# A change to a kernel

A Trainium2 kernel in raw Bass. Each change is traced through the code before it is run; then its result is given, and at the end why.

## The inputs

The reference program's inputs, by name, type and shape:

~~~text
x: float32 [8, 256, 256]
ctx_768: float32 [8, 256, 192]
g_xattn: float32 [2]
g_ffn: float32 [2]
L0_xattn_q_w: float32 [256, 256]
L0_xattn_q_b: float32 [256]
L0_xattn_kv_w: float32 [192, 512]
L0_xattn_kv_b: float32 [512]
L0_xattn_proj_w: float32 [256, 256]
L0_xattn_proj_b: float32 [256]
L0_ffn_gate_w: float32 [8, 256]
L0_ffn_correction_bias: float32 [8]
L0_ffn_Wg: float32 [8, 256, 128]
L0_ffn_Wu: float32 [8, 256, 128]
L0_ffn_Wd: float32 [8, 128, 256]
L0_ffn_Wg_s: float32 [256, 128]
L0_ffn_Wu_s: float32 [256, 128]
L0_ffn_Wd_s: float32 [128, 256]
L1_xattn_Wq: float32 [256, 256]
L1_xattn_bq: float32 [256]
L1_xattn_Wk: float32 [192, 256]
L1_xattn_bk: float32 [256]
L1_xattn_Wv: float32 [192, 256]
L1_xattn_bv: float32 [256]
L1_xattn_Wo: float32 [256, 256]
L1_xattn_bo: float32 [256]
L1_ffn_Wr: float32 [256, 8]
L1_ffn_br: float32 [8]
L1_ffn_W1: float32 [8, 256, 1024]
L1_ffn_b1: float32 [8, 1024]
L1_ffn_W2: float32 [8, 1024, 256]
L1_ffn_b2: float32 [8, 256]
~~~

## The kernel

This version passes the check below. Parts that the changes do not touch are left out, as marked.

~~~python
from collections import defaultdict, namedtuple
from contextlib import ExitStack
import concourse.bass as bass
from concourse import mybir
F32 = mybir.dt.float32
F32R = mybir.dt.float32r
I32 = mybir.dt.int32
BF16 = mybir.dt.bfloat16
U32 = mybir.dt.uint32
ALU = mybir.AluOpType
ACT = mybir.ActivationFunctionType
AX = mybir.AxisListType.X
P = 128
LOG_P = 7
NB, S, D = 8, 256, 256
CTX = 192
H, HD = 16, 16
# ... lines 18 to 21 left out
NG, TKG, TOPK0 = 4, 2, 4
E1, H1, TOPK1 = 8, 1024, 2
JH = H1 // P
SLOTS = 256
BT = SLOTS // P
BLOCKS = NB * S * TOPK1 // SLOTS + E1 - 1
COLS = BLOCKS * BT
PICKS = TOPK1 * NT
WIDE = D + E1
CLAMP = 10000.0
EPS = 1e-5
QSCALE = HD ** -0.5
NEG_INF = -1e9
PARTS = 3
FULL = PARTS * HD
ROWS = FULL + 2
HALF = 64
# ... lines 39 to 45 stand in the diff
EXPERTS0_STEP = 20
FINISH_STEP = 5
KEPT_FROM = 4
def layer_of(u):
    return u // NB
def batch_of(u):
    return u % NB
def base(u):
    return LEAD + PAIRS * u
def make_plan():
    at = defaultdict(list)
    for u in range(UNITS):
        g = 2 * base(u)
# ... lines 59 to 72 stand in the diff
        at[e + 19].append(("turn_values", 2 * u + 1))
        at[e + 21].append(("attn_turn", u))
        at[e + 23].append(("project", u))
    at[2 * base(0)].append(("out_bias", 0))
    at[2 * base(2)].append(("gate_turn", 0))
    g = 2 * base(NB)
    at[g].append(("out_bias", 1))
    at[g + 6].append(("mean_v", 0))
# ... lines 81 to 87 stand in the diff
        at[e + 6].append(("route0", b))
        at[e + 8].append(("groups0", b))
        at[e + 9].append(("ranks0", b))
        at[e + 10].append(("weights0", b))
        for n in range(N0):
            at[e + 7 + EXPERTS0_STEP * n // N0].append(("gate_up", N0 * b + n))
            at[e + 12 + EXPERTS0_STEP * n // N0].append(("down0", N0 * b + n))
    g = 2 * base(UNITS - 1)
    at[g - 20].append(("load_alternative", 0))
    at[g - 13].append(("any_nan", 0))
    at[g - 11].append(("spread_nan", 0))
# ... lines 99 to 105 stand in the diff
        at[g + 2].append(("stats", ("finish", b)))
        at[g + 4].append(("normal", ("finish", b)))
        at[g + 6].append(("turn", ("finish", b)))
        at[g + 8].append(("logits1", b))
        at[g + 9].append(("soft1", b))
        at[max(g + 10, 2 * base(UNITS) + 1 + b)].append(("count1", b))
        at[g + 11].append(("weights1", b))
        if b == NB - 1:
            at[g + 12].append(("tables", 0))
        at[g + 13].append(("bias_turn", b))
        at[g + 15].append(("bias1", b))
    return at
PLAN = make_plan()
SLOTS_IN_ALL = max(PLAN) // 2 + 3
NORMS = [n for g in sorted(PLAN) for stage, n in PLAN[g] if stage == "stats"]
NORM_NO = {n: i for i, n in enumerate(NORMS)}
XN_NO = {n: i for i, n in enumerate(n for n in NORMS if n[0] != "finish")}
SPLITS = {}
SEMAPHORES = """const ident_ready gates_in gates_ready x_in0 x_in1 x_in2 x_in3 x_in4 x_in5 x_in6 x_in7 ctx_in0 ctx_in1 attn_w_in0 attn_w_in1 wq_ready ffn0_in
router_in pad_out ones_filled ctx_turned ctxT_ready ctxT_out ctxT_in0 ctxT_in1 ctxT_in2
# ... lines 126 to 128 left out
lower_in0 lower_in1 qk2_done clip_done exp_done pv_done taken values_turned recip_done normal_done attn_turned
# ... lines 130 to 135 left out
xs_hi xs_lo own_chain own_ready up_mm relu_done h_hi h_lo down_mm y_ready added""".split()
# ... lines 137 to 152 left out
def share_banks():
    bank_of, uses = {}, []
    for g in sorted(PLAN):
        for stage, n in PLAN[g]:
            if stage in ("load", "stack", "stats", "normal", "take", "groups0", "ranks0", "weights0", "any_nan",
                         "reload", "load_alternative", "pick_z", "soft1", "count1", "weights1", "tables") or (stage == "ctx" and layer_of(n)):
                continue
            i = len(uses)
            bank_of[stage, n] = (i % 3, bank_release(*uses[i - 3]) if i >= 3 else None)
            uses.append((stage, n))
    return bank_of
BANK_OF = share_banks()
def build(nc, a, out):
    es = ExitStack()
    first = ExitStack()
    sem = Semaphores(*[es.enter_context(nc.semaphore(name)) for name in SEMAPHORES])
    by_name = dict(zip(SEMAPHORES, sem))
    def sb(name, shape, dt=F32):
        return es.enter_context(nc.sbuf_tensor(name, shape, dt))
    def sba(name, shape, dt=F32):
        return first.enter_context(nc.sbuf_tensor(name, shape, dt))
    qk_dram = [nc.dram_tensor(f"qk_{l}", (NB, 4, D, S), F32).ap() for l in range(2)]
    max_dram = [nc.dram_tensor(f"max_{l}", (NB, 3 * H * TT, P), F32).ap() for l in range(2)]
    ctxT_dram = nc.dram_tensor("ctx_t", (NB, 2, CROWS, S), F32).ap()
    z_dram = nc.dram_tensor("z_rows", (NB, S, D), F32).ap()
    zalt_dram = nc.dram_tensor("zalt_rows", (NB, D), F32).ap()
    xn1_dram = nc.dram_tensor("rows1", (NB * S + P, WIDE), F32).ap()
    by_query = es.enter_context(nc.psum_tensor("by_query", [P, 2, 512], F32))
    by_key = es.enter_context(nc.psum_tensor("by_key", [P, 2, 512], F32))
    value_bank = es.enter_context(nc.psum_tensor("value_bank", [P, 512], F32))
    banks = [es.enter_context(nc.psum_tensor(f"bank{i}", [P, 512], F32)) for i in range(3)]
    up_bank = [by_query[:, 0, :], by_query[:, 1, :], by_key[:, 0, :], by_key[:, 1, :]]
    turn_bank, down_bank = [value_bank, banks[0]], [banks[1], banks[2]]
    x = sb("x", [P, NT, D])
    ident = sb("ident", [P, P])
    ones = sb("ones", [P, P])
    tg = sb("tg", [P, 4])
    zero_row = sb("zero_row", [P, WIDE])
    g_raw = sb("g_raw", [P, 4])
    minus_half = sb("minus_half", [P, TT])
    before = sb("before", [P, 8, 8])
    after = sb("after", [P, 8, 8])
    keep_row = sb("keep_row", [P, 1], I32)
    mask = sb("mask", [P, NT, E1], BF16)
    picks = sb("picks", [P, TOPK1, NT, E1])
    tri = sb("tri", [P, P], BF16)
    ones_bf = sb("ones_bf", [P, P], BF16)
    steps = sb("steps", [P, E1, NB * S // SLOTS])
    block_no = sb("block_no", [P, BLOCKS, E1])
    column_row = sb("column_row", [P, COLS])
    place_row = sb("place_row", [P, P])
    expert_row = sb("expert_row", [P, E1])
    part_no = sb("part_no", [P, 1])
    spare_row = sb("spare_row", [P, 1])
    tile_start = sb("tile_start", [P, TOPK1 * NT])
    row_no = sb("row_no", [P, 1])
    b2 = sb("b2", [E1, D])
    wq = [sba(f"wq{l}", [P, KC, D]) for l in range(2)]
    wkv = [sba(f"wkv{l}", [CROWS, 2, 2 * D]) for l in range(2)]
    stack_q = [sba(f"stack_q{i}", [P, PAIRS, S], F32R) for i in range(SETS)]
    stack_k = [sba(f"stack_k{i}", [P, PAIRS, S], F32R) for i in range(SETS)]
    norm_small = [(sba(f"stats{i}", [P, TT, 6]), sba(f"moments{i}", [P, TT, 2]), sba(f"rstd{i}", [P, 6, TT]))
                  for i in range(3)]
    ctx_tok = [sba(f"ctx_tok{i}", [P, TT, CTX]) for i in range(2)]
    wo = [sba(f"wo{l}", [P, KC, D]) for l in range(2)]
    qkb = [sba(f"qkb{l}", [P, 2, KC]) for l in range(2)]
    vb = [sba(f"vb{l}", [P, KC]) for l in range(2)]
    ob = [sba(f"ob{l}", [P, D]) for l in range(2)]
    w_gate0 = sba("w_gate0", [P, KC, N0, I0])
    w_up0 = sba("w_up0", [P, KC, N0, I0])
    w_down0 = sba("w_down0", [P, N0, D])
    gate_wT = sba("gate_wT", [P, KC, E0])
    corr = sba("corr", [P, E0])
    values = [sba(f"values{i}", [P, 2, H, 2 * HD]) for i in range(2)]
    xn = [sba(f"xn{i}", [P, TT, D]) for i in range(2)]
    xnT = [sba(f"xnT{i}", [P, KC, S]) for i in range(3)]
    ctxT = [sba(f"ctxT{i}", [CROWS, 2, S]) for i in range(3)]
    split = [(sba(f"hi{i}", [P, KC, S], F32R), sba(f"lo{i}", [P, KC, S], F32R)) for i in range(2)]
    rowmax = [sba(f"rowmax{i}", [P, H, TT]) for i in range(2)]
    shift = sba("shift", [P, 3, H * TT])
# ... lines 233 to 239 stand in the diff
    attnT = sba("attnT", [P, KC, S])
    summed = sba("summed", [P, TT, D])
    nan_sum = sba("nan_sum", [P, NB, 2, KC])
    ctx_sum = sba("ctx_sum", [CROWS, 2, NB])
    wT = sba("wT", [E1, TT * P])
    hidden0 = [sba(f"hidden0_{i}", [P, S]) for i in range(6)]
    act_gate = [sba(f"act_gate{i}", [P, S]) for i in range(2)]
    act_t = [sba(f"act_t{i}", [P, S]) for i in range(2)]
    rt = sba("rt", [P, 12, TT, 8])
    pairs = sba("pairs", [P, 2, TT, 8, 8])
    expert_cols = [sba(f"expert_cols{i}", [P, TT, N0]) for i in range(2)]
    flag = sba("flag", [P, 4])
    gate_rows = hidden0[2][0:E0, :]
    vm, zalt = (ctx_tok[i][0:NB, :, :].rearrange("p t c -> p (t c)")[:, 0:D] for i in range(2))
    vmT = sba("vmT", [P, KC, NB])
    route1 = [sba(f"route1_{i}", [P, 8, TT, E1]) for i in range(2)]
    wr = sba("wr", [P, KC, E1])
    br = sba("br", [P, E1])
    def in_place_of(t, i, width):
        dims = "p a b c -> p (a b c)" if len(t.shape) == 4 else "p a b -> p (a b)"
        flat = t[(slice(None),) * len(t.shape)].rearrange(dims)
        return flat[:, i * TT * width:(i + 1) * TT * width].rearrange("p (t d) -> p t d", t=TT)
    wide_rows = [in_place_of(w_gate0, i, WIDE) for i in range(4)]
# ... lines 263 to 267 left out
    over = sb("over", [P, E1, NB * S // SLOTS])
# ... lines 269 to 275 left out
    in_tile = sb("in_tile", [P, PICKS, COLS])
    in_tile_no = sb("in_tile_no", [P, PICKS, 2, COLS], BF16)
# ... lines 278 to 283 left out
    tok = sb("tok", [P, 3, COLS])
    token_i = sb("token_i", [P, COLS], I32)
# ... lines 286 to 289 left out
    xs_in = [sb(f"xs_in{i}", [P, BT, WIDE]) for i in range(4)]
# ... lines 291 to 293 left out
    own = [sb(f"own{i}", [P, 2, BT, E1]) for i in range(4)]
# ... lines 295 to 305 left out
    def x_tiles(b):
        return x[:, TT * b:TT * b + TT, :]
    def turned_of(norm):
        kind, n = norm
        return xnT[{"query": 0, "ffn0": 1 + n % 2, "finish": n % 3}[kind]]
    def x_ready(engine, kind, n):
        if kind == "query" and n < NB:
            engine.wait_ge(x_in[n], 16)
        elif kind == "query":
            engine.wait_ge(sem.x_acc, N0 * (n - NB + 1))
        elif kind == "ffn0":
            engine.wait_ge(sem.x0_ready, n + 1)
        else:
            engine.wait_ge(sem.x_final, n + 1)
    def everything_is_stored(engine):
        engine.wait_ge(sem.counted, NB)
        engine.wait_ge(sem.weights1_done, NB)
        engine.wait_ge(sem.exp1_done, NB)
        for stored in rows_out:
            engine.wait_ge(stored, 32)
        engine.wait_ge(sem.pad_out, 32)
    block = es.enter_context(nc.Block())
    @block.sync
    def _(sp):
        def load_x(b):
            sp.dma_start(x_tiles(b), a["x"][b].rearrange("(t p) d -> p t d", p=P)).then_inc(x_in[b], 16)
        def load_ctx(b):
            if b >= 2:
                sp.wait_ge(sem.ctx_turned, b - 1)
            sp.dma_start(ctx_tok[b % 2][:, :, :], a["ctx_768"][b].rearrange("(t p) d -> p t d", p=P)).then_inc(
                ctx_in[b % 2], 16)
        def load_attention_weights(l):
            if l == 0:
                q_w, q_b, o_w, o_b = a["L0_xattn_q_w"], a["L0_xattn_q_b"], a["L0_xattn_proj_w"], a["L0_xattn_proj_b"]
                k_w, v_w = a["L0_xattn_kv_w"][:, 0:D], a["L0_xattn_kv_w"][:, D:2 * D]
                k_b, v_b = a["L0_xattn_kv_b"][0:D], a["L0_xattn_kv_b"][D:2 * D]
            else:
                q_w, q_b, o_w, o_b = a["L1_xattn_Wq"], a["L1_xattn_bq"], a["L1_xattn_Wo"], a["L1_xattn_bo"]
                k_w, v_w, k_b, v_b = a["L1_xattn_Wk"], a["L1_xattn_Wv"], a["L1_xattn_bk"], a["L1_xattn_bv"]
            for dst, src in (
                (wq[l][:, :, :], q_w.rearrange("(k p) n -> p k n", p=P)),
# ... lines 347 to 350 left out
            ):
                sp.dma_start(dst, src).then_inc(attn_w_in[l], 16)
            for dst, col in ((qkb[l][:, 0, :], q_b), (qkb[l][:, 1, :], k_b), (vb[l][:, :], v_b)):
                sp.dma_start(dst, col.rearrange("(k p) -> p k", p=P),
                             allow_slow_non_contiguous=True).then_inc(attn_w_in[l], 16)
        def load_experts0():
            sp.dma_start(gate_rows, a["L0_ffn_gate_w"]).then_inc(sem.ffn0_in, 16)
            sp.dma_start(corr[:, :], a["L0_ffn_correction_bias"].partition_broadcast(P)).then_inc(sem.ffn0_in, 16)
            for k in range(KC):
                rows = slice(k * P, k * P + P)
                for t, w, shared in ((w_gate0, a["L0_ffn_Wg"], a["L0_ffn_Wg_s"]), (w_up0, a["L0_ffn_Wu"], a["L0_ffn_Wu_s"])):
                    sp.dma_start(t[:, k, 0:E0, :], w[:, rows, :].rearrange("e p i -> p e i")).then_inc(sem.ffn0_in, 16)
                    sp.dma_start(t[:, k, E0, :], shared[rows, :]).then_inc(sem.ffn0_in, 16)
            sp.dma_start(w_down0[:, 0:E0, :], a["L0_ffn_Wd"].rearrange("e i d -> i e d")).then_inc(sem.ffn0_in, 16)
            sp.dma_start(w_down0[:, E0, :], a["L0_ffn_Wd_s"]).then_inc(sem.ffn0_in, 16)
        def load_router():
            sp.dma_start(wr[:, :, :], a["L1_ffn_Wr"].rearrange("(k p) e -> p k e", p=P)).then_inc(sem.router_in, 16)
            sp.dma_start(br[:, :], a["L1_ffn_br"].partition_broadcast(P)).then_inc(sem.router_in, 16)
            sp.dma_start(b2[:, :], a["L1_ffn_b2"]).then_inc(sem.b2_in, 16)
            sp.dma_start(xn1_dram[NB * S:NB * S + P, :], zero_row[:, :]).then_inc(sem.pad_out, 16)
            sp.dma_start(out[NB * S:NB * S + P, :], zero_row[:, 0:D]).then_inc(sem.pad_out, 16)
        def context(u):
            if layer_of(u) == 0:
                sp.wait_ge(sem.ctxT_ready, u + 1)
                sp.dma_start(ctxT_dram[u].rearrange("k p s -> p k s"), ctxT[u % 3][:, :, :]).then_inc(sem.ctxT_out, 16)
        def reload_context(u):
            sp.wait_ge(sem.ctxT_out, 16 * NB)
            sp.wait_ge(sem.v_mm, u - 2)
            sp.dma_start(ctxT[u % 3][:, :, :], ctxT_dram[batch_of(u)].rearrange("k p s -> p k s")).then_inc(
                ctxT_in[u % 3], 16)
        def load(u):
            if layer_of(u):
                reload_context(u)
            if u == 0:
                load_attention_weights(0)
            if u + 1 < NB:
                load_x(u + 1)
                load_ctx(u + 1)
            if u == 2:
                load_experts0()
# ... lines 391 to 411 left out
        def load_stacks(u):
            l, b, i = layer_of(u), batch_of(u), u % SETS
            sp.wait_ge(sem.ones_filled, min(u + 1, SETS))
            if u >= SETS:
                sp.wait_ge(sem.qk2_done, PAIRS * (u - SETS + 1))
            sp.wait_ge(sem.k_out, 32 * (u + 1))
            for blk in range(PARTS):
                src = qk_dram[l][b, 2 + blk % 2].rearrange("(h two d) s -> two d h s", two=2, d=HD)
                for side in range(2):
                    o = HALF * side + blk * HD
                    sp.dma_start(stack_k[i][o:o + HD, :, :].bitcast(F32), src[side]).then_inc(k_in[i], 16)
            sp.wait_ge(sem.q_out, 32 * (u + 1))
            for blk in range(PARTS):
                src = qk_dram[l][b, blk // 2].rearrange("(h two d) s -> two d h s", two=2, d=HD)
                for side in range(2):
                    o = HALF * side + blk * HD
                    sp.dma_start(stack_q[i][o:o + HD, :, :].bitcast(F32), src[side]).then_inc(q_in[i], 16)
        def place_shift(u):
# ... lines 430 to 433 left out
            src = max_dram[l][b, 0:2 * H * TT].rearrange("(j h two t) q -> two j h (t q)", j=2, two=2, t=TT)
            for side in range(2):
                o = HALF * side + FULL
                sp.dma_start(stack_q[u % SETS][o:o + 2, :, :].bitcast(F32), src[side]).then_inc(sem.shift_in, 16)
# ... lines 438 to 440 left out
        def load_lower(u, p):
            b = batch_of(u)
            j = PAIRS * b + p
# ... lines 444 to 486 left out
        def store_rows(b):
            sp.wait_ge(sem.weights1_done, b + 1)
            sp.dma_start(xn1_dram[b * S:b * S + S, :].rearrange("(t p) d -> p t d", p=P),
# ... lines 490 to 497 left out
        for g in range(SLOTS_IN_ALL):
            u, p = divmod(g - base(0) - LAG, PAIRS)
            if NB <= u < UNITS and 1 <= p < PAIRS - 1:
# ... lines 501 to 509 left out
        sp.wait_ge(sem.added, 16 * COLS)
    @block.tensor
    def _(pe):
# ... lines 513 to 542 left out
        def vprod(u):
            l, c = layer_of(u), ctxT[u % 3]
            bank = open_bank("vprod", u)
            for kt in range(2):
                for k in range(2):
                    mm = pe.matmul(bank[:, kt * D:kt * D + D], c[:, k, kt * P:kt * P + P], wkv[l][:, k, D:2 * D],
# ... lines 549 to 557 left out
        def turn(norm):
            kind, n = norm
            src = wide_rows[n % 4] if kind == "finish" else xn[XN_NO[norm] % 2]
            bank = open_bank("turn", norm)
            pe.wait_ge(sem.norm_done, NORM_NO[norm] + 1)
            for k in range(KC):
                for t in range(TT):
                    o = k * S + t * P
                    tr = pe.transpose(bank[:, o:o + P], src[:, t, k * P:k * P + P], ident[:, :])
            tr.then_inc(sem.turned, 1)
        def qprod(u):
            l, no = layer_of(u), NORM_NO["query", u]
            bank = open_bank("qprod", u)
            pe.wait_ge(sem.xnT_ready, no + 1)
            for mt in range(KC):
                for k in range(KC):
                    mm = pe.matmul(bank[:, mt * S:mt * S + S], wq[l][:, k, mt * P:mt * P + P], turned_of(("query", u))[:, k, :],
                                   start=k == 0, stop=k == 1)
            mm.then_inc(sem.q_mm, 1)
        def scores_by_query(u, p):
            i, sq, sk = PAIRS * u + p, stack_q[u % SETS], stack_k[u % SETS]
# ... lines 579 to 583 left out
            for t in range(TT):
                for side in range(2):
                    rows = slice(HALF * side, HALF * side + FULL)
# ... lines 587 to 594 left out
        def scores_by_key(u, p):
            i, sq, sk = PAIRS * u + p, stack_q[u % SETS], stack_k[u % SETS]
            if p == 0:
                pe.wait_ge(sem.shift_in, 32 * (u + 1))
            if i > PAIRS * NB:
                pe.wait_ge(sem.clip_done, i - PAIRS * NB)
            elif i:
                pe.wait_ge(sem.exp_done, i)
            for kt in range(2):
                for side in range(2):
                    rows = slice(HALF * side, HALF * side + ROWS)
                    mm = pe.matmul(by_key[:, side, kt * S:kt * S + S], sk[rows, p, kt * P:kt * P + P], sq[rows, p, :],
                                   start=True, stop=True)
            mm.then_inc(sem.qk2_done, 1)
        def weigh_values(u, j):
            i = PAIRS * u + 2 * j
            if j == 0:
                pe.wait_ge(sem.v_ready, u + 1)
            if j % 2 == 0 and (u or j):
                pe.wait_ge(sem.taken, 2 * u + j // 2)
            pe.wait_ge(sem.exp_done, i + 2)
            o = (j % 2) * S
# ... lines 617 to 623 stand in the diff
            pe.wait_ge(sem.taken, p + 1)
            for t in range(TT):
                for c in range(2):
                    o = (t * 2 + c) * P
                    tr = pe.transpose(bank[:, o:o + P], weighted[:, c, t * P:t * P + P], ident[:, :])
            tr.then_inc(sem.values_turned, 1)
        def attn_turn(u):
            bank = open_bank("attn_turn", u)
            pe.wait_ge(sem.normal_done, 2 * u + 2)
            for k in range(KC):
                for t in range(TT):
                    o = k * S + t * P
                    tr = pe.transpose(bank[:, o:o + P], attn[:, t, k * P:k * P + P], ident[:, :])
            tr.then_inc(sem.attn_turned, 1)
        def project(u):
            bank = open_bank("project", u)
            pe.wait_ge(sem.attnT_ready, u + 1)
# ... lines 641 to 661 left out
        def gate_up(i):
            b, n = divmod(i, N0)
# ... lines 664 to 712 left out
        def count1(b):
            counts = by_query[:, 0, :]
            if b == 0:
                pe.wait_ge(sem.max_done, PAIRS * UNITS)
# ... lines 717 to 728 left out
        def bias_turn(b):
            bank = open_bank("bias_turn", b)
            pe.wait_ge(sem.weights1_done, b + 1)
            for t in range(TT):
                tr = pe.transpose(bank[0:E1, t * P:t * P + P], wide_rows[b % 4][:, t, D:WIDE], ident[:, :])
# ... lines 734 to 739 left out
                mm = pe.matmul(bank[:, t * D:t * D + D], wT[:, t * P:t * P + P], b2[:, :], start=True, stop=True)
            mm.then_inc(sem.bias1_mm, 1)
        stages = {"ctx": ctx, "kprod": kprod, "vprod": vprod, "turn": turn, "qprod": qprod, "out_bias": out_bias,
                  "mean_v": mean_v, "bias_turn": bias_turn, "bias1": bias1,
                  "shift_turn": shift_turn, "turn_values": turn_values, "attn_turn": attn_turn, "project": project,
                  "gate_turn": gate_turn, "route0": route0, "gate_up": gate_up, "down0": down0,
                  "spread_nan": spread_nan, "mean_turn": mean_turn, "mean_project": mean_project,
                  "logits1": logits1, "count1": count1}
        pe.wait_ge(sem.const, 1)
        for g in range(SLOTS_IN_ALL):
            v, q = divmod(g - base(0), PAIRS)
            if 0 <= v < UNITS:
                scores_by_query(v, q)
            for stage, n in PLAN[2 * g]:
                if stage in stages:
                    stages[stage](n)
# ... lines 756 to 762 stand in the diff
                if stage in stages:
                    stages[stage](n)
        pe.wait_ge(sem.tile_no, 2)
        for i in range(PICKS):
            if i % (PICKS // 4) == 0:
                pe.wait_ge(sem.at_place_ready, i // (PICKS // 4) + 1)
            mm = pe.matmul(down_bank[0][:, 0:2 * COLS], at_place[:, i, :], in_tile_no[:, i, :, :].rearrange("p a b -> p (a b)"),
                           start=i == 0, stop=i == PICKS - 1)
        mm.then_inc(sem.tokens_mm, 1)
        pe.wait_ge(sem.x_done, NB)
        pe.wait_ge(sem.biases_in, 16)
        pe.wait_ge(sem.onehotT_ready, 1)
        for j in range(JH):
            mm = pe.matmul(down_bank[1][:, j * BLOCKS:j * BLOCKS + BLOCKS], b1[:, j * P:j * P + P], onehotT[0:E1, :],
                           start=True, stop=True)
        mm.then_inc(sem.b1_mm, 1)
        def turn_rows(i):
# ... lines 780 to 782 left out
            for k in range(KC):
                for t in range(BT):
# ... lines 785 to 803 left out
        def down(i):
            (hh, hl), (h2, l2), bank = hidden1[i % 2], w2_split[i % 2], down_bank[i % 2]
# ... lines 806 to 810 left out
            for j in range(JH):
                if j % 2 == 0:
                    pe.wait_ge(sem.h_lo, 4 * i + j // 2 + 1)
                for t in range(BT):
# ... lines 815 to 829 left out
    def _(ac):
# ... lines 831 to 860 left out
        def vprod(u):
            if u >= 2:
                ac.wait_ge(sem.pv_done, 4 * (u - 1))
# ... lines 864 to 877 left out
        def normal(norm):
            kind, n = norm
            no = NORM_NO[norm]
            r = norm_small[no % 3][2]
            if kind == "finish":
# ... lines 883 to 897 left out
        def turn(norm):
            no = NORM_NO[norm]
            kind, n = norm
            if kind == "query" and n:
                ac.wait_ge(sem.q_mm, n)
            elif kind == "ffn0" and n >= 2:
                ac.wait_ge(sem.gu_done, N0 * (n - 1))
            elif kind == "finish" and n >= 3:
                ac.wait_ge(sem.logits_mm, n - 2)
            elif kind == "finish":
                ac.wait_ge(sem.q_mm, UNITS)
                ac.wait_ge(sem.gu_done, N0 * NB)
            ac.wait_ge(sem.turned, no + 1)
            ac.activation(turned_of(norm)[:, :, :].rearrange("p k s -> p (k s)"), banks[BANK_OF["turn", norm][0]][:, :],
                          ACT.Copy).then_inc(sem.xnT_ready, 1)
        def shift_turn(u):
            if u:
                ac.wait_ge(sem.shift_out, 16 * u)
            ac.wait_ge(sem.shift_turned, u + 1)
            ac.activation(shiftT[:, :], banks[BANK_OF["shift_turn", u][0]][0:3 * H * TT, 0:P], ACT.Copy).then_inc(
# ... lines 918 to 932 stand in the diff
                ac.wait_ge(sem.values_turned, p)
            ac.wait_ge(sem.pv_done, 2 * (p + 1))
            ac.activation(weighted[:, :, :].rearrange("p g s -> p (g s)"), value_bank[:, :], ACT.Copy).then_inc(
                sem.taken, 1)
        def attn_turn(u):
            if u:
                ac.wait_ge(sem.wo_done, u)
            ac.wait_ge(sem.attn_turned, u + 1)
            ac.activation(attnT[:, :, :].rearrange("p k s -> p (k s)"), banks[BANK_OF["attn_turn", u][0]][:, :],
                          ACT.Copy).then_inc(sem.attnT_ready, 1)
        def gate_turn(_):
            ac.wait_ge(sem.gate_turned, 1)
            ac.activation(gate_wT[:, :, :].rearrange("p k e -> p (k e)"), banks[BANK_OF["gate_turn", 0][0]][:, 0:KC * E0],
                          ACT.Copy).then_inc(sem.gate_wT_ready, 1)
        def route0(b):
            if b:
                ac.wait_ge(sem.cw_ready, 2 * b)
            ac.wait_ge(sem.routed0, b + 1)
            ac.activation(rt[:, 0, :, :], banks[BANK_OF["route0", b][0]][:, 0:TT * E0].rearrange("p (t e) -> p t e", t=TT),
                          ACT.Exp, scale=-1.0).then_inc(sem.sig_exp, 1)
# ... lines 953 to 962 left out
        def soft1(b):
            ac.wait_ge(sem.soft_ready, b + 1)
            ac.activation(route1[b % 2][:, 3, :, :], route1[b % 2][:, 2, :, :], ACT.Exp).then_inc(sem.exp1_done, 1)
# ... lines 966 to 968 left out
        stages = {"ctx": ctx, "kprod": kprod, "qprod": qprod, "vprod": vprod, "mean_v": mean_v, "normal": normal,
                  "turn": turn, "shift_turn": shift_turn, "bias_turn": bias_turn, "take": take, "attn_turn": attn_turn, "gate_turn": gate_turn, "route0": route0, "gate_up": gate_up,
                  "mean_turn": mean_turn, "soft1": soft1}
        for g in range(SLOTS_IN_ALL):
# ... lines 973 to 975 left out
            u, p = divmod(g - base(0) - LAG, PAIRS)
# ... lines 977 to 982 left out
        ac.activation(b1_all[:, :, :].rearrange("p j b -> p (j b)"), down_bank[1][:, 0:JH * BLOCKS], ACT.Copy).then_inc(
# ... lines 984 to 1013 left out
        def weigh(i):
            ac.wait_ge(sem.own_ready, i + 1)
            if i >= 3:
                ac.wait_ge(sem.added, 16 * BT * (i - 2))
            ac.wait_ge(sem.down_mm, i + 1)
            for t in range(BT):
                op = ac.activation(ysb[i % 3][:, t, :], down_bank[i % 2][:, t * D:t * D + D], ACT.Copy,
# ... lines 1021 to 1039 left out
    def _(dv):
# ... lines 1041 to 1046 left out
        def stats(norm):
# ... lines 1048 to 1085 left out
        def maxima(u, p):
            i = PAIRS * u + p
# ... lines 1088 to 1092 left out
        def shifts(u):
            flat = rowmax[u % 2][:, :, :].rearrange("p h t -> p (h t)")
            dv.wait_ge(sem.max_done, PAIRS * (u + 1))
# ... lines 1096 to 1105 left out
        def clip(u, p):
            i = PAIRS * u + p
            j = i - PAIRS * NB
# ... lines 1109 to 1117 left out
        def turn_values(p):
            u, pair = divmod(p, 2)
# ... lines 1120 to 1214 left out
        def down0(i):
            b, n = divmod(i, N0)
# ... lines 1217 to 1229 left out
        def any_nan(_):
# ... lines 1231 to 1237 left out
            dv.tensor_tensor(flag[:, 1:2], flag[:, 0:1], flag[:, 0:1], ALU.is_equal).then_inc(sem.flag_ready, 1)
        def spread_nan(_):
# ... lines 1240 to 1243 left out
            dv.tensor_scalar(keep_row[:, :], zero_row[:, 0:1], flag[:, 2:3], None, ALU.add).then_inc(sem.keep_ready, 1)
# ... lines 1245 to 1267 left out
        def logits1(b):
            r1 = route1[b % 2]
            lg, tiles = r1[:, 0, :, :], slice(TT * b, TT * b + TT)
# ... lines 1271 to 1279 left out
            for r in range(TOPK1):
                link(dv.tensor_scalar(picks[:, r, tiles, :], r1[:, 1, :, :], float(r), None, ALU.is_equal))
# ... lines 1282 to 1290 left out
        def weights1(b):
            r1, tiles = route1[b % 2], slice(TT * b, TT * b + TT)
# ... lines 1293 to 1301 left out
            dv.tensor_tensor(wide_rows[b % 4][:, :, D:WIDE], r1[:, 4, :, :], mask[:, tiles, :], ALU.mult).then_inc(
# ... lines 1303 to 1306 left out
        def table(op):
            chain[0] += 1
            op.then_inc(sem.table_chain, 1)
        def tabled():
            dv.wait_ge(sem.table_chain, chain[0])
        def tables(_):
            dv.wait_ge(sem.counted, NB)
            table(dv.tensor_copy(c(0), by_query[:, 0, NT * E1:NT * E1 + E1]))
            tabled()
            table(dv.tensor_tensor(over[:, :, :], c(0).unsqueeze(2).broadcast_to([P, E1, NB * S // SLOTS]), steps[:, :, :],
                                   ALU.is_gt))
            tabled()
            table(dv.tensor_reduce(c(1), over[:, :, :], AX, ALU.add))
            tabled()
            table(dv.tensor_tensor(cum[:, :, :], before[:, :, :], c(1).unsqueeze(1).broadcast_to([P, E1, E1]), ALU.mult))
            tabled()
            table(dv.tensor_reduce(c(2), cum[:, :, :], AX, ALU.add))
            tabled()
            table(dv.tensor_scalar(c(4), c(2), float(SLOTS), None, ALU.mult))
            table(dv.tensor_tensor(c(3), c(2), c(1), ALU.add))
            tabled()
            table(dv.tensor_tensor(ended[:, :, :], block_no[:, :, :], c(3).unsqueeze(1).broadcast_to([P, BLOCKS, E1]),
                                   ALU.is_ge))
            tabled()
            table(dv.tensor_reduce(block_e[:, :], ended[:, :, :], AX, ALU.add))
            tabled()
            table(dv.tensor_scalar(block_e[:, :], block_e[:, :], E1 - 1.0, None, ALU.min))
            tabled()
            dv.tensor_copy(block_i[:, :], block_e[:, :]).then_inc(sem.block_ready, 1)
            dv.tensor_scalar(onehotT[:, :], block_e[:, :], part_no[:, 0:1], None, ALU.is_equal).then_inc(sem.onehotT_ready, 1)
            table(dv.tensor_tensor(slots_all[:, :, :], by_query[:, 0, 0:NT * E1].rearrange("p (t e) -> p t e", e=E1),
                                   c(4).unsqueeze(1).broadcast_to([P, NT, E1]), ALU.add))
            tabled()
            table(dv.tensor_tensor(slots_pick[:, :, :, :], picks[:, :, :, :],
                                   slots_all[:, :, :].unsqueeze(1).broadcast_to([P, TOPK1, NT, E1]), ALU.mult))
            tabled()
            table(dv.tensor_reduce(slot_f[:, :], slots_pick[:, :, :, :].rearrange("p r t e -> p (r t) e"), AX, ALU.add))
            tabled()
            table(dv.tensor_copy(slot_i[:, 0, :], slot_f[:, :]))
            tabled()
            table(dv.tensor_scalar(slot_i[:, 1, :], slot_i[:, 0, :], P - 1, None, ALU.bitwise_and))
            table(dv.tensor_scalar(slot_i[:, 2, :], slot_i[:, 0, :], LOG_P, None, ALU.logical_shift_right))
            tabled()
            table(dv.tensor_copy(place_tile[:, :, :], slot_i[:, 1:3, :]))
            tabled()
            dv.tensor_tensor(in_tile[:, :, :], place_tile[:, 1, :].unsqueeze(2).broadcast_to([P, PICKS, COLS]),
                             column_row[:, :].unsqueeze(1).broadcast_to([P, PICKS, COLS]), ALU.is_equal).then_inc(
                sem.in_tile_ready, 1)
            dv.wait_ge(sem.in_tile_ready, 1)
            dv.tensor_tensor(in_tile_no[:, :, 0, :], in_tile[:, :, :], tile_start[:, :].unsqueeze(2).broadcast_to(
                [P, PICKS, COLS]), ALU.mult).then_inc(sem.tile_no, 1)
            quarter = PICKS // 4
            for q in range(4):
                part = slice(q * quarter, (q + 1) * quarter)
                dv.tensor_tensor(at_place[:, part, :], place_tile[:, 0, part].unsqueeze(2).broadcast_to([P, quarter, P]),
                                 place_row[:, :].unsqueeze(1).broadcast_to([P, quarter, P]), ALU.is_equal).then_inc(
                    sem.at_place_ready, 1)
            table(dv.tensor_tensor(onehot[:, :, :], expert_row[:, :].unsqueeze(1).broadcast_to([P, BLOCKS, E1]),
                                   block_e[:, :].unsqueeze(2).broadcast_to([P, BLOCKS, E1]), ALU.is_equal))
# ... lines 1366 to 1376 left out
        stages = {"stats": stats, "kprod": kprod, "qprod": qprod, "out_bias": out_bias, "bias1": bias1,
# ... lines 1378 to 1380 left out
        for g in range(SLOTS_IN_ALL):
# ... lines 1382 to 1384 left out
            if g == base(0) - 2:
                for i in range(1, SETS):
                    fill_ones(i)
            v, q = divmod(g - base(0), PAIRS)
            if 0 <= v < UNITS:
                maxima(v, q)
                if q == PAIRS - 1:
                    shifts(v)
            for stage, n in PLAN[2 * g]:
                if stage in stages:
                    stages[stage](n)
            u, p = divmod(g - base(0) - LAG, PAIRS)
            if NB <= u < UNITS:
                clip(u, p)
            if g == base(NB) - 20:
                dv.wait_ge(attn_w_in[1], ATTN_W)
                dv.tensor_scalar(qkb[1][:, 0, :], qkb[1][:, 0, :], QSCALE, None, ALU.mult)
                dv.tensor_scalar(wq[1][:, :, :], wq[1][:, :, :], QSCALE, None, ALU.mult).then_inc(sem.wq_ready, 1)
        dv.wait_ge(sem.tokens_mm, 1)
        table(dv.tensor_scalar(tok[:, 0, :], down_bank[0][:, COLS:2 * COLS], 0.0, spare_row[:, 0:1], ALU.is_equal, ALU.mult))
        table(dv.tensor_copy(tok[:, 1, :], down_bank[0][:, 0:COLS]))
        tabled()
        table(dv.scalar_tensor_tensor(tok[:, 2, :], down_bank[0][:, COLS:2 * COLS], -1.0, tok[:, 1, :], ALU.add, ALU.add))
        tabled()
        dv.tensor_tensor(token_i[:, :], tok[:, 2, :], tok[:, 0, :], ALU.add).then_inc(sem.tokens_ready, 1)
        def split_w1(i):
            dv.wait_ge(sem.w1_hi, i + 1)
            dv.tensor_tensor(w1_split[i % 2][1][:, :, :], w1_raw[i % 2][:, :, :],
                             w1_split[i % 2][0][:, :, :].bitcast(F32), ALU.subtract).then_inc(sem.w1_lo, 1)
        def split_w2(i):
            dv.wait_ge(sem.w2_hi, i + 1)
            dv.tensor_tensor(w2_split[i % 2][1][:, :, :], w2_raw[i % 2][:, :, :],
                             w2_split[i % 2][0][:, :, :].bitcast(F32), ALU.subtract).then_inc(sem.w2_lo, 1)
        def split_rows(i):
            xh, xl = xs_split[i % 3]
            dv.wait_ge(sem.xs_hi, i + 1)
            dv.tensor_tensor(xl[:, :, :].rearrange("p k s -> p (k s)"), turn_bank[i % 2][:, :],
                             xh[:, :, :].rearrange("p k s -> p (k s)").bitcast(F32), ALU.subtract).then_inc(sem.xs_lo, 1)
            if i >= 4:
                dv.wait_ge(sem.y_ready, i - 3)
            dv.tensor_tensor(own[i % 4][:, 0, :, :], xs_in[i % 4][:, :, D:WIDE],
                             onehot[:, i:i + 1, :].broadcast_to([P, BT, E1]), ALU.mult).then_inc(sem.own_chain, 1)
            dv.wait_ge(sem.own_chain, i + 1)
            dv.tensor_reduce(own[i % 4][:, 1, :, 0], own[i % 4][:, 0, :, :], AX, ALU.add).then_inc(sem.own_ready, 1)
        def hidden(i):
# ... lines 1430 to 1432 left out
            for pair in range(JH // 2):
                n = 4 * i + pair
                part = slice(2 * pair, 2 * pair + 2)
# ... lines 1436 to 1457 left out
    def _(po):
        made = [0]
        def made_const(op):
            made[0] += 1
            op.then_inc(sem.ident_ready, 1)
            po.wait_ge(sem.ident_ready, made[0])
        def triangle(t, size, pattern, multiplier):
            made_const(po.memset(t, 1.0))
            made_const(po.affine_select(out=t, in_=t, compare_op=ALU.is_gt, fill=0.0, base=0, pattern=pattern,
                                        channel_multiplier=multiplier))
        made_const(po.memset(ident[:, :], 0.0))
        made_const(po.affine_select(out=ident[:, :], in_=ident[:, :], compare_op=ALU.not_equal, fill=1.0, base=0,
                                    pattern=[[-1, P]], channel_multiplier=1))
        made_const(po.memset(ones_bf[:, :], 1.0))
        made_const(po.memset(ones[:, :], 1.0))
        made_const(po.memset(zero_row[:, :], 0.0))
        made_const(po.memset(minus_half[:, :], -0.5))
        triangle(before[:, :, :], 8, [[1, 8], [-1, 8]], 0)
        triangle(after[:, :, :], 8, [[-1, 8], [1, 8]], 0)
        triangle(tri[:, :], P, [[1, P]], -1)
        for t, pattern, base, by_partition in (
            (steps[:, :, :], [[0, E1], [SLOTS, NB * S // SLOTS]], 0, 0),
            (block_no[:, :, :], [[1, BLOCKS], [0, E1]], 0, 0),
            (column_row[:, :], [[1, COLS]], 0, 0),
            (place_row[:, :], [[1, P]], 0, 0),
            (expert_row[:, :], [[1, E1]], 0, 0),
            (part_no[:, :], [[0, 1]], 0, 1),
            (spare_row[:, :], [[0, 1]], NB * S + 1, 1),
            (tile_start[:, :], [[0, TOPK1], [P, NT]], 0, 0),
        ):
            made_const(po.iota(t, pattern, base=base, channel_multiplier=by_partition, allow_small_or_imprecise_dtypes=True))
        po.iota(row_no[:, :], [[0, 1]], base=1, channel_multiplier=1,
                allow_small_or_imprecise_dtypes=True).then_inc(sem.const, 1)
        roots = [0]
        def chained(op):
            roots[0] += 1
            op.then_inc(sem.rstd_chain, 1)
            po.wait_ge(sem.rstd_chain, roots[0])
        def stats(norm):
            no = NORM_NO[norm]
            _, m, r = norm_small[no % 3]
            if no >= 3:
                po.wait_ge(sem.norm_done, no - 2)
            po.wait_ge(sem.moments, no + 1)
            po.tensor_scalar(r[:, 5, :], m[:, :, 0], -1.0, None, ALU.mult)
            chained(po.tensor_scalar(r[:, 0, :], m[:, :, 1], EPS, None, ALU.add))
            chained(po.tensor_tensor(r[:, 1, :], r[:, 0, :], minus_half[:, :], ALU.pow))
            chained(po.tensor_tensor(r[:, 2, :], r[:, 1, :], r[:, 1, :], ALU.mult))
            chained(po.tensor_tensor(r[:, 2, :], r[:, 2, :], r[:, 0, :], ALU.mult))
            chained(po.tensor_scalar(r[:, 2, :], r[:, 2, :], -0.5, 1.5, ALU.mult, ALU.add))
            chained(po.tensor_tensor(r[:, 3, :], r[:, 1, :], r[:, 2, :], ALU.mult))
            po.tensor_tensor(r[:, 4, :], r[:, 5, :], r[:, 3, :], ALU.mult).then_inc(sem.rstd, 1)
        def add_out_bias(u):
            if layer_of(u):
                return
            po.wait_ge(sem.norm_done, NORM_NO["query", u] + 1)
            po.wait_ge(sem.obias_ready, 2)
            po.tensor_tensor(x_tiles(u), x_tiles(u), ob[0][:, :].unsqueeze(1).broadcast_to([P, TT, D]),
                             ALU.add).then_inc(sem.x_plus, 1)
        def pick_z(b):
            if b == NB - 1:
                return
            po.wait_ge(sem.x_acc, N0 * (b + 1))
            po.wait_ge(sem.z_picked, b + 1)
            po.tensor_tensor(x_tiles(b), x_tiles(b), z_rows[b % 4], ALU.add).then_inc(sem.x_final, 1)
        stages = {"stats": stats, "vprod": add_out_bias, "pick_z": pick_z}
        for f in range(2 * SLOTS_IN_ALL):
            for stage, n in PLAN[f - 1]:
                if stage in stages:
                    stages[stage](n)
        everything_is_stored(po)
        po.wait_ge(sem.tokens_ready, 1)
        def gather(i):
            if i >= 4:
                po.wait_ge(sem.xs_turned, i - 3)
                po.wait_ge(sem.own_chain, i - 3)
            for t in range(BT):
                po.indirect_dma_start(xs_in[i % 4][:, t, :], None, xn1_dram[:, :], bass.IndirectOffsetOnAxis(
                    ap=token_i[:, BT * i + t:BT * i + t + 1].bitcast(U32), axis=0)).then_inc(rows_in[i % 4], 16)
        for i in range(4):
            gather(i)
        for i in range(BLOCKS):
# ... lines 1540 to 1549 stand in the diff
    es.close()
def kernel(**inputs):
    import numpy as np
    import concourse.bacc as bacc
    from concourse.bass_utils import run_bass_kernel_spmd
    nc = bacc.Bacc("TRN2", target_bir_lowering=False, num_devices=1)
    arrays, aps = {}, {}
    for name, value in inputs.items():
        v = np.ascontiguousarray(value)
        arrays[f"in_{name}"] = v
        aps[name] = nc.dram_tensor(f"in_{name}", v.shape, mybir.dt.from_np(v.dtype), kind="ExternalInput").ap()
    out = nc.dram_tensor("out_x", (NB * S + P, D), F32, kind="ExternalOutput").ap()
    build(nc, aps, out)
    r = run_bass_kernel_spmd(nc, [arrays], core_ids=[0])
    return r.results[0]["out_x"][0:NB * S].reshape(NB, S, D)
~~~

## The check

Each version is built for the chip and then run in the instruction-level simulator with its race detector on. The run must end, and the outputs must be finite and agree with the reference within bounds. A version can fail by a data race, a semaphore race, a deadlock, NaN or inf, wrong values, a read of memory that it has not written, or a refusal by the build. The simulator fills memory that was never written with NaN and refuses most reads of bytes that still belong to an earlier tile. The race detector takes semaphore waits and drains, with what follows from them, as order. Queue order serves between TensorE's matmuls and transposes, except in the row-tile case below; on another engine it does not order a compute instruction's write after an earlier compute instruction's read, whatever the distance. It also counts as data races, when nothing orders them, two engines on one PSUM bank and 32-partition quadrant, reads included; two matmuls from different row tiles of one tiling mode into one bank and quadrant; and two Pool instructions in which different Q7 cores both read or both write the same 16 partitions, the cores being counted from each operand's start partition. A wait on an engine's compute instruction covers its earlier compute instructions. Most reads of SBUF or PSUM bytes last written under another tensor's name are refused, padding included.

## Change 1, to the kernel above

~~~diff
--- before.py
+++ after.py
@@ -39,7 +39,7 @@
 PAIRS = H // 2
 CROWS = CTX // 2
 UNITS = 2 * NB
-LAG = 11
+LAG = 10
 LEAD = 18
 SETS = 3
 N0 = E0 + 1
@@ -59,14 +59,14 @@
         at[g - 34].append(("load", u))
         at[g - 28].append(("ctx", u))
         at[g - 25].append(("kprod", u))
-        at[g - 24].append(("stats", ("query", u)))
-        at[g - 22].append(("normal", ("query", u)))
+        at[g - 23].append(("stats", ("query", u)))
+        at[g - 21].append(("normal", ("query", u)))
         at[g - 19].append(("turn", ("query", u)))
         at[g - 16].append(("qprod", u))
         at[g - 10].append(("stack", u))
         at[g + 13].append(("vprod", u))
         at[g + 16].insert(0, ("shift_turn", u))
-        e = g + 2 * LAG
+        e = g + 2 * LAG + 2
         at[e + 9].append(("take", 2 * u))
         at[e + 11].append(("turn_values", 2 * u))
         at[e + 17].append(("take", 2 * u + 1))
@@ -81,7 +81,7 @@
     at[g + 10].append(("mean_turn", 0))
     at[g + 15].append(("mean_project", 0))
     for b in range(NB):
-        e = 2 * base(0) + 2 * LAG + 24 + EXPERTS0_STEP * b
+        e = 2 * base(0) + 2 * LAG + 25 + EXPERTS0_STEP * b
         at[e].append(("stats", ("ffn0", b)))
         at[e + 2].append(("normal", ("ffn0", b)))
         at[e + 5].append(("turn", ("ffn0", b)))
@@ -99,7 +99,7 @@
     for b in range(NB):
         g = 2 * base(UNITS - 1) - 9 + FINISH_STEP * b
         if b >= KEPT_FROM:
-            g = max(g, 2 * base(NB + b) + 2 * LAG + 24)
+            g = max(g, 2 * base(NB + b) + 2 * LAG + 26)
         if b < KEPT_FROM:
             at[g - 9].append(("reload", b))
         at[g].append(("pick_z", b))
@@ -233,7 +233,7 @@
     shiftT = sba("shiftT", [3 * H * TT, P])
     clipped = [sba(f"clipped{i}", [P, 2, 2, S]) for i in range(2)]
     lower = [sba(f"lower{i}", [P, 2, S]) for i in range(2)]
-    probs = [sba(f"probs{i}", [P, 2, 2, S]) for i in range(3)]
+    probs = [sba(f"probs{i}", [P, 2, 2, S]) for i in range(4)]
     weighted = sba("weighted", [P, 2, S])
     recip = sba("recip", [P, TT, 8])
     attn = sba("attn", [P, TT, D])
@@ -617,7 +617,7 @@
             for kt in range(2):
                 for c in range(4):
                     mm = pe.matmul(value_bank[32 * c:32 * c + 32, o:o + S], values[u % 2][:, kt, 4 * j + c, :],
-                                   probs[(i + c // 2) % 3][:, c % 2, kt, :], start=kt == 0, stop=kt == 1)
+                                   probs[(i + c // 2) % 4][:, c % 2, kt, :], start=kt == 0, stop=kt == 1)
             mm.then_inc(sem.pv_done, 1)
         def turn_values(p):
             bank = open_bank("turn_values", p)
@@ -756,7 +756,7 @@
             u, p = divmod(g - base(0) - LAG, PAIRS)
             if 0 <= u < UNITS:
                 scores_by_key(u, p)
-            u, p = divmod(g - base(0) - LAG - 2, PAIRS)
+            u, p = divmod(g - base(0) - LAG - 3, PAIRS)
             if 0 <= u < UNITS and p % 2 == 0:
                 weigh_values(u, p // 2)
             for stage, n in PLAN[2 * g + 1]:
@@ -918,15 +918,15 @@
                 sem.shiftT_ready, 1)
         def exponentials(u, p):
             i = PAIRS * u + p
-            if i >= 3:
-                ac.wait_ge(sem.pv_done, (i - 3) // 2 + 1)
+            if i >= 4:
+                ac.wait_ge(sem.pv_done, (i - 4) // 2 + 1)
             if layer_of(u):
                 ac.wait_ge(sem.clip_done, i - PAIRS * NB + 1)
                 src = clipped[i % 2][:, :, :, :].rearrange("p h k s -> p (h k s)")
             else:
                 ac.wait_ge(sem.qk2_done, i + 1)
                 src = by_key[:, :, :].rearrange("p h s -> p (h s)")
-            ac.activation(probs[i % 3][:, :, :, :].rearrange("p h k s -> p (h k s)"), src, ACT.Exp).then_inc(
+            ac.activation(probs[i % 4][:, :, :, :].rearrange("p h k s -> p (h k s)"), src, ACT.Exp).then_inc(
                 sem.exp_done, 1)
         def take(p):
             if p:
@@ -1540,10 +1540,10 @@
             if i + 4 < BLOCKS:
                 gather(i + 4)
             po.wait_ge(sem.y_ready, i + 1)
+            if i:
+                po.wait_ge(sem.added, 16 * BT * i)
             for t in range(BT):
                 n = BT * i + t
-                if n:
-                    po.wait_ge(sem.added, 16 * n)
                 po.indirect_dma_start(out[:, :], bass.IndirectOffsetOnAxis(
                     ap=token_i[:, n:n + 1].bitcast(U32), axis=0), ysb[i % 3][:, t, :], None,
                     compute_op=ALU.add).then_inc(sem.added, 16)
~~~

### Trace

1. Hunks in order.
 - `LAG` 11→10: slots of `scores_by_key`, `clip`, the exponentials, and the `sp` loop keyed on LAG.
 - Query `stats`/`normal` one half-slot later; `e = g + 2*LAG + 2`.
 - `ffn0` start: `2*LAG + 24`→`2*LAG + 25`.
 - Kept `finish` floor: `2*LAG + 24`→`2*LAG + 26`.
 - `probs`: three buffers→four, +4096 bytes per partition.
 - `weigh_values` reads `probs[... % 4]`.
 - `weigh_values` slot: `LAG + 2`→`LAG + 3`.
 - Exponentials: `% 4`, `pv_done` wait at distance 4.
 - Pool tail: the `added` wait is taken once per block instead of before each of the two accumulating scatters into `out`.

2. Plan offsets. `e` was g+22 and is g+20+2 = g+22, so take, turn, attn_turn and project keep their places. The finish floor was 22+24 = 46 and is 20+26 = 46. `weigh_values` was slot base+13 and stays 13. The query stats now fall at 36+16u-23 = 13+16u, and the ffn0 stats at 36+20+25+20b = 81+20b (was 82+20b).

3. Does ffn0 stats 0 come before its x? Project(0) sits at 36+22+23 = 81, the same key as stats ffn0 0. Project is appended by the first loop and stats by the later one, so the list has project first. For b=7, stats is at 221 and project at 81+112 = 193. The DVE project body is left out, but the order of stages does not invert.

4. Are norm numbers consistent across engines? Ties need 13+16u = 81+20b, so b=3, u=8 (141). The normals tie at 143 in the same append order; the turns come at 145 and 146. Elsewhere the gap is a multiple of 4, and an ffn0 turn at s+5 precedes a query turn at s+4+4. The order stays the same. The last query norm, u=15, is at 253. The last down0 of b=7 is near 221+12+17 = 250 if N0 is 9, so `x_acc` is still produced earlier. E0's line is left out.

5. The probs ring. Exp i writes `probs[i % 4]`. For i=4 it waits `pv_done >= (4-4)//2+1 = 1`, the pair that read buffers 0 and 1. For i=5 it also waits 1; i=6 and i=7 wait 2; i=127 waits 123//2+1 = 62, which is pair 61 = exps 122 and 123. Reader: i=2 uses `probs[(2 + c//2) % 4]`, buffers 2 and 3, after `exp_done >= 4`. Writer and reader agree, and no overwrite is possible.

6. Does that ring deadlock? PE runs weigh pair 0 at slot 13, needing exps 0 and 1. Before it at slot 13 is `scores_by_key` 3, which waits `exp_done >= 3`; exps 0 to 2 have no pv wait. At slot 16, key product 6 waits for exp 5, which waits for pair 0 from slot 13. A middle trip, i=60 at slot 70, waits for exp 59, which needs pair 27 (start 54, slot 67). The last, i=127 at slot 137, needs exp 126 and so pair 61 (start 122, slot 135). All are issued earlier; closed. Take at 36+31 = 67, odd half of slot 33 (base+15), follows pair 1 in the same slot; the bank reuse at pair 2 is two slots later.

7. Is the shift there one slot earlier? `shift_turn` is at g+16, slot base+8; `scores_by_key(u,0)` is at base+10 and waits `shift_in >= 32*(u+1)`. The wait protects the bytes. The slot where `sp` calls `place_shift` and `load_lower` is left out, so queue order there cannot be fully checked. On DVE, `maxima(u,7)` and `shifts(u)` are at base+7, before the clip at base+10.

8. Space. 4096 bytes more in the `first` stack. The whole total cannot be formed because several allocations are left out.

9. Tail, semaphore values. Block 0 issues two scatters with no wait; block 1 waits 32, block 12 waits 384, block 22 waits 704. COLS = 46, so the final wait is 736. Both increments of earlier blocks are needed for each wait, and none of the later ones can be in flight. `weigh(i)` waits `16 * BT * (i - 2)`: for i=3 this is 32, block 0 complete, which frees `ysb[0]`. No semaphore race and no early overwrite of `ysb`.

10. Tail, destinations. Inside block i, scatters t=0 and t=1 both use `out[:, :]` with `compute_op=ALU.add`, on the Pool queue, with nothing between them. Can they hit one row? Real tokens: a block belongs to one expert, and the two picks of a token are different experts by rank, so real rows do not repeat between the columns.

11. Padding slots are different. `tok[:, 0, :]` is `(down_bank[0][:, COLS:2 * COLS] == 0) * spare_row`, and `spare_row` on partition p is NB*S+1+p = 2049+p. `tok[:, 2, :]` is then -1, so `token_i` is 2048+p. It depends on the partition only, not on the column. If slot p of column 0 and slot p of column 1 are both empty, both scatters accumulate into row 2048+p of `out`.

12. Must such a block exist? BLOCKS is 16+7 = 23, i.e. 5888 slots for 4096 picks, leaving 1792 empty. If some block is wholly unused, every p collides. If all 23 are used, the 1792 empty slots lie in at most eight last blocks, so one has at least 224 empty and at most 32 filled. Its column 0 is empty from partition 32 on and its column 1 is empty throughout, so rows 2080 to 2175 collide. It happens for any routing.

13. Is there order between the scatters? The Trainium skill's DMA page says two DMAs through the same engine or queue are not ordered, and that an accumulate reads its destination and writes it later, so another accumulate landing in between is lost; the completion semaphore must be awaited. The removed `po.wait_ge(sem.added, 16 * n)` was that wait for odd n. The new block wait covers only n even. The `y_ready` wait concerns the source, not the destination. A detector that takes the declared range `out[:, :]` sees an overlap too. Values survive: padding rows of `xn1_dram` are zero, so the own weight is zero, and the host drops those rows. That does not order the accesses.

14. Weighing. The ring, the plan shifts and the semaphore counts hold on the printed lines. The unordered pair of accumulates on DRAM rows 2048+p is present for every routing. Deadlock through the unseen `sp` lines and lack of SBUF are only possible. The forecast is a data race on `out`.

Verdict before the run: it fails with a data race (chance of passing: 14 in 100).

### Result

The version failed with a data race.

~~~text
RaceCondition: Single-core race (core 0)
READ(out_x) without proper synchronization with prior op WRITE(out_x) that updates added to 176, but this READ only waited on added >= 160. Both are SDMA packets (numbered per (queue, engine) ring, over the whole run, in the order their producers registered them): prior is packet #30 on SWDGE queue 0 (qPoolDynamic) engine 0; current is packet #31 on SWDGE queue 0 (qPoolDynamic) engine 0: same ring (engine 0), but no packet from #30 up to (not including) #31 carries DMB, and a bit on the later packet itself orders nothing before it. Remedy: DMB on the earlier packet (or one between them) if the [cut]
Prior Instruction I-14180 :  PL DMACopy out=[dt.float32@out_x_set:[[256, 2176], [1, 256]]] in=[dt.float32@x_set+1024:[[4096, 128], [1, 256]], dt.uint32@token_i_set+10:[[46, 128], [1, 1]], R[Pool_last_index_14178]] queue=qPoolDynamic mode=Copy oob_is_err=True cce_op=AluOpType.add single_packet=False ant_dge_precooked=False  update:S[added]+=16
Current Instruction I-14183 :  PL DMACopy out=[dt.float32@out_x_set:[[256, 2176], [1, 256]]] in=[dt.float32@x_set+1280:[[4096, 128], [1, 256]], dt.uint32@token_i_set+11:[[46, 128], [1, 1]], R[Pool_last_index_14181]] queue=qPoolDynamic mode=Copy oob_is_err=True cce_op=AluOpType.add single_packet=False ant_dge_precooked=False  update:S[added]+=16
~~~

## Trying a fix

Steps 9 to 13 found it. Prior I-14180 is n = 10, raising `added` to 176; current I-14183 is n = 11, after a wait of only 160 = 16 * BT * 5. The odd column needs `added` >= 16 * n. The message's remedy is cut.

~~~diff
--- before.py
+++ after.py
@@ -1545,4 +1545,6 @@
             for t in range(BT):
                 n = BT * i + t
+                if t:
+                    po.wait_ge(sem.added, 16 * n)
                 po.indirect_dma_start(out[:, :], bass.IndirectOffsetOnAxis(
                     ap=token_i[:, n:n + 1].bitcast(U32), axis=0), ysb[i % 3][:, t, :], None,
~~~

With BT = 2 the block wait serves every even n above 0 and the new wait every odd n, so each accumulate follows all earlier ones, as in the passing kernel. The last count stays 16 * 46 = 736, no later increment is in flight at either of these waits, and no memory is added. The reported pair belongs to the tail, so the shifted plan and the `probs` ring had probably run without an error. What remains is a fault later in the tail or wrong values. Chance of passing: 93 in 100.

The patched version passed the check.

The run confirms that the wait before each odd column ends the race; the patched version was not run on a chip. It cures the fault, but gives up the tail's part of the change: the waits hold each n from 1 to 45 to 16 * n, as before the change, also where both columns hold only real rows. The plan shifts and the four-buffer `probs` ring stay. This run tested the two together, with the tail's waits as before the change, and no run tested either by itself. No other printed place needs mending.

## Why change 1 failed

The rule that decides the case is on the Trainium skill's DMA page: sharing a ring or queue does not put a later DMA's read after an earlier DMA's write, and an accumulate that may meet another access of the same bytes must wait for the earlier DMA's semaphore. Before the change, `po.wait_ge(sem.added, 16 * n)` supplied that wait for every column after the first.

On a chip an addition to a spare row could be lost, but `kernel` returns only `[0:NB * S]`, so the result would be unharmed (not run).

The trace in hindsight. The forecast was right; steps 11 to 13 decided it.

Step 4, "Ties need 13+16u = 81+20b, so b=3, u=8 (141)", misses b=7, u=13, both 221; the same append order holds there.

Step 6, "i=127 at slot 137, needs exp 126", is false: for i above 64 the wait is `clip_done`, here at least 63. The clip body is left out.

Step 13, "A detector that takes the declared range `out[:, :]` sees an overlap too", holds as worded but probably does not describe this checker: blocks 0 to 4 issued the same unordered pairs over `out[:, :]`, yet the pair reported is in block 5. That suggests that actual rows count.

Step 7's `place_shift` slot, step 8's space and step 4's E0 rested on left-out lines. The patched version keeps the ring and plan shifts and passes, which settles those doubts for the simulator.

To carry over. When a per-DMA wait between accumulating scatters is widened to one wait per group, work out the destination rows of every index in the group, padding indices included, and check that none repeats across the DMAs left unordered.
